# A change to a kernel

A Trainium2 kernel in raw Bass for eight cores. Each change is traced through the code before it is run; then its result is given, and at the end why.

## The inputs

From the reference program:

~~~python
kernel_name = 'mk_prb_d1_jaxref_1024_a71427'
def setup_inputs(seed: int = 0):
    np.random.seed(seed)
    _w = jnp.asarray
    def _L0_attn_setup():
        import jax, jax.numpy as jnp
        import numpy as np
        H = 1024
        NH = 16
        HD = H // NH
        key = jax.random.key(seed)
        ks = jax.random.split(key, 9)
        s = 0.02
        return {'hidden_states': jax.random.normal(ks[0], (2, 2048, H), dtype=jnp.float32), 'Wq': jax.random.normal(ks[1], (H, H), dtype=jnp.float32) * s, 'bq': jnp.zeros((H,), dtype=jnp.float32), 'Wk': jax.random.normal(ks[2], (H, H), dtype=jnp.float32) * s, 'bk': jnp.zeros((H,), dtype=jnp.float32), 'Wv': jax.random.normal(ks[3], (H, H), dtype=jnp.float32) * s, 'bv': jnp.zeros((H,), dtype=jnp.float32), 'Wo': jax.random.normal(ks[4], (H, H), dtype=jnp.float32) * s, 'bo': jnp.zeros((H,), dtype=jnp.float32)}
    _L0_attn_in = _L0_attn_setup()
    def _L0_ffn_setup():
        import jax, jax.numpy as jnp
        import numpy as np
        B, N, D = (4, 2048, 1024)
        SPARSITY = 0.01
        key = jax.random.key(seed)
        k1, k2, k3 = jax.random.split(key, 3)
        x = jax.random.normal(k1, (B, N, D), dtype=jnp.float32)
        spatial = jax.random.normal(k2, (D, D), dtype=jnp.float32) * 0.02
        freq = jnp.fft.fft(spatial, axis=-1)
        k = int(D * SPARSITY)
        mag = jnp.abs(freq)
        kth = jax.lax.top_k(mag, k)[0][:, -1:]
        w_sparse = jnp.where(mag >= kth, freq, 0.0 + 0j)
        bias = jax.random.normal(k3, (D,), dtype=jnp.float32) * 0.01
        return {'x': x, 'w_freq_real': jnp.real(w_sparse).astype(jnp.float32), 'w_freq_imag': jnp.imag(w_sparse).astype(jnp.float32), 'bias': bias}
    _L0_ffn_in = _L0_ffn_setup()
    _d = {
        "L0_attn_hidden_states": _L0_attn_in["hidden_states"],
        "L0_attn_Wq": _L0_attn_in["Wq"],
        "L0_attn_bq": _L0_attn_in["bq"],
        "L0_attn_Wk": _L0_attn_in["Wk"],
        "L0_attn_bk": _L0_attn_in["bk"],
        "L0_attn_Wv": _L0_attn_in["Wv"],
        "L0_attn_bv": _L0_attn_in["bv"],
        "L0_attn_Wo": _L0_attn_in["Wo"],
        "L0_attn_bo": _L0_attn_in["bo"],
        "L0_ffn_w_freq_real": _L0_ffn_in["w_freq_real"],
        "L0_ffn_w_freq_imag": _L0_ffn_in["w_freq_imag"],
        "L0_ffn_bias": _L0_ffn_in["bias"],
    }
    _x0 = _d["L0_attn_hidden_states"]
    _d["L0_attn_hidden_states"] = jax.random.normal(jax.random.fold_in(jax.random.key(seed), 1), (8, 4096, 1024), dtype=_x0.dtype)
    del _x0
    return _d
~~~

## The kernel

This version passes the check below. Parts that the changes do not touch are left out, as marked.

~~~python
import contextlib
import numpy as np
import concourse.bass as bass
import concourse.mybir as mybir
from concourse.bass_utils import run_bass_kernel_spmd
F32 = mybir.dt.float32
F16 = mybir.dt.float16
AF = mybir.ActivationFunctionType
ALU = mybir.AluOpType
T = 4096
D = 1024
NPAIR = 8
NG = 64
NST = 16
NSTEP = NG * NST
# ... lines 16 to 31 stand in the diff
        self.con_ord = {}
        self.where = {}
        self.bank = {}
        self.before = {}
        self.last_bank = 1
        self.holder = [None, None]
# ... lines 38 to 47 stand in the diff
        self.where[kind] = j
        self.bank[j] = 1 - self.last_bank
        if kind[0] != "Z":
            self.last_bank = self.bank[j]
        self.before[j] = self.holder[self.bank[j]]
        self.holder[self.bank[j]] = j
        return j
    def _end(self, j):
        if self.jobs[j][0] != "Z":
# ... lines 57 to 74 stand in the diff
            if d == 0:
                if g + 2 < NG:
                    first.append(("Q", g + 2))
                if p < 7:
# ... lines 79 to 90 stand in the diff
                credit -= self.cost(kind)
                here.append((now, at))
                at += 1
# ... lines 94 to 105 stand in the diff
        self._end(self.z_last)
        if now is not None:
            self._end(now)
            self.tail.append(now)
        for kind in back + [("O", 56 + i) for i in range(8)]:
# ... lines 111 to 123 stand in the diff
    nc = bass.Bass("TRN2", target_bir_lowering=False)
    x_d = nc.dram_tensor("x", [T, D], F32, kind="ExternalInput").ap()
    wq_d = nc.dram_tensor("wq", [128, 8, 1024], F32, kind="ExternalInput").ap()
    wk_d = nc.dram_tensor("wk", [128, 8, 1024], F32, kind="ExternalInput").ap()
    wv_d = nc.dram_tensor("wv", [128, 4, 2048], F32, kind="ExternalInput").ap()
    wo_d = nc.dram_tensor("wo", [128, 8, 1024], F32, kind="ExternalInput").ap()
    bqk_d = nc.dram_tensor("bqkT", [128, 16], F32, kind="ExternalInput").ap()
    bo_d = nc.dram_tensor("bo_row", [1, D], F32, kind="ExternalInput").ap()
    fb_d = nc.dram_tensor("fb_row", [1, D], F32, kind="ExternalInput").ap()
# ... lines 133 to 140 stand in the diff
    out_d = nc.dram_tensor("out", [T, D], F32, kind="ExternalOutput").ap()
    part_d = nc.dram_tensor("part_scr", [64, 128, 512], F32, kind="Internal").ap()
    def sb(name, cols, dt=F16):
        return nc.alloc_sbuf_tensor(name, [128, cols], dt).ap()
    XNT = sb("xnt", 8 * T)
    SL = sb("slots", 9 * 4096)
    KB = sb("kbuf", 2 * 4096)
    QB = sb("qbuf", 3 * 512)
    PB = sb("pbuf", NP * 2048)
    PSB = sb("psum_p", 2 * 2048)
    WKB = sb("wkb", 2 * 1024)
    WQB = sb("wqb", 2 * 1024)
    WVB = sb("wvb", 2048)
    XH = sb("xh", 3 * 512, F32)
    RT = sb("rt", 512, F32)
    R16 = sb("r16", 16, F32)
    BVB = sb("bvb", 512)
    BZ = sb("bz", 1024)
    EB = sb("ebt", 128)
    ID = sb("identt", 128)
# ... lines 161 to 169 stand in the diff
    def ot(p):
        return slot(8 if p == 0 else p - 1)
    def pbuf(s):
        return PB[:, (s % NP) * 2048:(s % NP + 1) * 2048]
    def psb(g):
        return PSB[:, (g % 2) * 2048:(g % 2 + 1) * 2048]
    def qbuf(g):
        return QB[:, (g % 3) * 512:(g % 3 + 1) * 512]
    def kbuf(p):
# ... lines 179 to 202 stand in the diff
        s_wo = sem("wo_in")
        s_hl = [sem(f"half_in{i}") for i in range(3)]
        s_hs = [sem(f"half_out{i}") for i in range(3)]
        s_ms = sem("memsets")
        s_st = sem("stats")
        s_rs = sem("rstd")
# ... lines 209 to 219 stand in the diff
        s_add = sem("adds")
        s_z = sem("sums")
        s_nrm = sem("norm")
        s_fil = sem("filler")
        s_con2 = sem("consumed")
        blk = stack.enter_context(nc.Block())
        def adds_at(s):
            g, d = divmod(s, NST)
            return g * (NST - 1) + max(d, 1)
        @blk.tensor
# ... lines 230 to 278 stand in the diff
                if i == 0 and plan.before[j] is not None:
                    te.wait_ge(s_con2, plan.con_ord[plan.before[j]] + 1)
                end = i == plan.n_slots(kind) - 1
                if kind[0] == "K":
# ... lines 283 to 286 left out
                    mm = te.matmul(b, w, XNT[:, i * T + tb * 512:i * T + (tb + 1) * 512],
                                   start=(i == 0), stop=end)
                elif kind[0] == "Q":
                    p, tb = divmod(kind[1], 8)
# ... lines 291 to 293 left out
                    mm = te.matmul(b, w, XNT[:, i * T + tb * 512:i * T + (tb + 1) * 512],
                                   start=(i == 0), stop=end)
                elif kind[0] == "V":
                    v, tt = kind[1:]
                    if i == 0 and tt == 0:
                        te.wait_ge(s_wv, (v + 1) * 48)
                    t, k = 2 * tt + i // 8, i % 8
                    mm = te.matmul(b[:, (i // 8) * 256:(i // 8 + 1) * 256],
                                   XNT[:, k * T + t * 128:k * T + (t + 1) * 128],
                                   WVB[:, k * 256:(k + 1) * 256],
                                   start=(k == 0), stop=(k == 7), skip_group_check=True)
# ... lines 305 to 317 stand in the diff
                        te.wait_ge(s_wo, 16)
                        te.wait_ge(s_nrm, 3 * (57 + t // 4))
                    mm = te.matmul(b, ot(i)[:, t * 128:(t + 1) * 128],
                                   XNT[:, i * T + h * 512:i * T + (h + 1) * 512],
# ... lines 322 to 340 stand in the diff
                te.matmul(b[:, 0:512], k[0:64, kc * 128:(kc + 1) * 128], q[0:64, :],
                          start=True, stop=True)
                te.matmul(b[:, 512:1024], k[64:128, kc * 128:(kc + 1) * 128], q[64:128, :],
                          start=True, stop=True, tile_position=(64, 0)).then_inc(s_sc, 1)
            def values(u):
                g, kc = divmod(u, 32)
                p = pair_of(g)
# ... lines 348 to 355 stand in the diff
                          skip_group_check=True)
                mm = te.matmul(b[64:128, :], v[:, 64:128], e[:, 512:1024], start=(kc == 0),
                               stop=(kc == 31), tile_position=(0, 64), skip_group_check=True)
                if u % 2 == 1:
                    mm.then_inc(s_pv, 1)
            def sums(j):
                g = jobs[j][1]
                b, e = pf[plan.bank[j]], psb(g)
                te.wait_ge(s_con2, plan.con_ord[plan.before[j]] + 1)
                te.wait_ge(s_add, adds_at(NST * g + NST - 1))
                te.matmul(b[0:64, :], ONE, e[:, 0:512], start=True, stop=False, skip_group_check=True)
                te.matmul(b[64:128, :], ONE, e[:, 512:1024], start=True, stop=False,
                          tile_position=(0, 64), skip_group_check=True)
                te.matmul(b[0:64, :], ONE, e[:, 1024:1536], start=False, stop=True,
# ... lines 370 to 390 stand in the diff
                for i in range(at if j == now else 0, 8):
# ... lines 392 to 426 stand in the diff
                    sc.wait_ge(s_add, adds_at(s - NP))
# ... lines 428 to 470 stand in the diff
                if kind[0] == "K":
                    p, tb = kind[1:]
                    op = v.tensor_scalar(kbuf(p)[:, tb * 512:(tb + 1) * 512], b,
                                         BQK[:, 8 + p:9 + p], None, ALU.add)
                elif kind[0] == "Q":
                    p = kind[1] // 8
                    op = v.tensor_scalar(qbuf(kind[1]), b, BQK[:, p:p + 1], None, ALU.add)
                elif kind[0] == "V":
                    g2, tt = kind[1:]
                    dst = SL[:, 2 * g2 * 4096:(2 * g2 + 2) * 4096].rearrange(
# ... lines 481 to 496 stand in the diff
                v.wait_ge(s_z, g + 1)
                v.transpose(RT, pf[plan.bank[j]]).then_inc(s_con2, 1)
                v.wait_ge(s_con2, plan.con_ord[j] + 1)
# ... lines 500 to 502 left out
                            R16.unsqueeze(2).to_broadcast([128, 16, 32])).then_inc(s_nrm, 1)
                v.wait_ge(s_nrm, 3 * g + 2)
# ... lines 505 to 511 stand in the diff
                    if g >= 2:
                        v.wait_ge(s_z, g - 1)
                    v.tensor_tensor(psb(g), pbuf(s - 1), pbuf(s), ALU.add).then_inc(s_add, 1)
                elif d > 1:
# ... lines 516 to 525 stand in the diff
            for j in plan.tail:
                consume(j)
# ... lines 528 to 536 stand in the diff
                src = rows(x_d, r) if r < 64 else part_d[r - 64]
# ... lines 538 to 543 stand in the diff
                if r + 2 < 128:
                    load(r + 2)
                dst = part_d[r] if r < 64 else rows(out_d, r - 64)
                kind = ("F", r) if r < 64 else ("O", r - 64)
                sp.wait_ge(s_con2, plan.con_ord[plan.where[kind]] + 1)
                sp.dma_start(out=dst, in_=xh(r)).then_inc(s_hs[r % 3], 16)
            for b in range(3):
                sp.wait_ge(s_hs[b], len(range(b, 128, 3)) * 16)
        @blk.gpsimd
# ... lines 553 to 564 stand in the diff
                gp.dma_start(out=WKB[:, (p % 2) * 1024:(p % 2 + 1) * 1024],
                             in_=wk_d[:, p, :]).then_inc(s_wk[p % 2], 16)
            def load_wq(p):
                if p >= 2:
                    gp.wait_ge(s_fil, fil(("Q", 8 * (p - 2) + 7)))
                gp.dma_start(out=WQB[:, (p % 2) * 1024:(p % 2 + 1) * 1024],
                             in_=wq_d[:, p, :]).then_inc(s_wq[p % 2], 16)
            def load_wv(j):
# ... lines 573 to 602 stand in the diff
                if p in (1, 3):
                    load_wv((p + 3) // 2)
            gp.wait_ge(s_fil, max(fil(("Q", 57)), fil(("V", 3, 15)), fil(("K", 7, 7)), fil(("F", 63))))
            gp.dma_start(out=XNT.rearrange("p (j t) -> p j t", j=8)[:, :, 0:1024],
# ... lines 607 to 620 stand in the diff
           L0_attn_bk, L0_attn_Wv, L0_attn_bv, L0_attn_Wo, L0_attn_bo,
# ... lines 622 to 630 stand in the diff
    bv = np.asarray(L0_attn_bv, f).reshape(4, 1, 256)
    shared = {
        "wq": by_column(L0_attn_Wq, 8), "wk": by_column(L0_attn_Wk, 8),
        "wv": by_column(L0_attn_Wv, 4),
        "wo": np.ascontiguousarray(np.asarray(L0_attn_Wo, f).T.reshape(8, 128, D).transpose(1, 0, 2)),
        "bqkT": bqkT,
        "bo_row": np.asarray(L0_attn_bo, f).reshape(1, D),
        "fb_row": np.asarray(L0_ffn_bias, f).reshape(1, D),
        "bv_row": np.ascontiguousarray(np.broadcast_to(bv, (4, 2, 256)).reshape(4, 512)),
        "wr": np.ascontiguousarray(np.asarray(L0_ffn_w_freq_real, f)
                                   .reshape(8, 128, 8, 128).transpose(1, 2, 0, 3).reshape(128, 8, 1024)),
        "wi": np.ascontiguousarray(np.asarray(L0_ffn_w_freq_imag, f)
                                   .reshape(8, 128, 8, 128).transpose(1, 2, 0, 3).reshape(128, 8, 1024)),
# ... lines 644 to 646 left out
    for b in range(8):
        m = dict(shared)
        m["x"] = np.ascontiguousarray(x[b])
        in_maps.append(m)
    nc = build_nc()
    res = run_bass_kernel_spmd(nc, in_maps, core_ids=list(range(8)))
    out = np.stack([res.results[b]["out"] for b in range(8)], axis=0)
    return out.astype(np.float32)
~~~

## The check

Each version is built for the chip and then run in the instruction-level simulator with its race detector on. The run must end, and the outputs must be finite and agree with the reference within bounds. A version can fail by a data race, a semaphore race, a deadlock, NaN or inf, wrong values, a read of memory that it has not written, or a refusal by the build. The simulator fills memory that was never written with NaN and refuses most reads of bytes that still belong to an earlier tile.

## Change 1, to the kernel above

~~~diff
--- before.py
+++ after.py
@@ -16,16 +16,25 @@
 NTT = T // 128
 NP = 5
 LN64 = float(np.log(64.0))
-SLOTS_A_STEP = 2.35
+SLOTS_A_STEP = 2.6
 SLOTS_LAST = 3.0
+CREDIT_MAX = 3.5
+CHORE_A_STEP = 0.7
+FIRST_F = 20
 def pair_of(g):
     return g // 8
+def d1_kinds(cp):
+    return [("D1", cp + 2 * c, a) for a in range(8) for c in range(2)]
+def d2_kinds(r):
+    return [("D2", r, b, pp) for b in range(2) for pp in range(2)]
 class Plan:
     def __init__(self):
         self.jobs = []
         self.head = []
         self.slots = []
         self.done = []
+        self.chores = []
+        self.chore_ord = {}
         self.z_at = {}
         self.tail = []
         self.fil_ord = {}
@@ -38,10 +47,10 @@
         self._build()
     @staticmethod
     def n_slots(kind):
-        return {"V": 16, "F": 9}.get(kind[0], 8)
+        return {"V": 16, "F": 9, "D1": 4, "D2": 8}.get(kind[0], 8)
     @staticmethod
     def cost(kind):
-        return 0.5 if kind[0] == "V" else 1.0
+        return 0.5 if kind[0] in ("V", "D2") else 1.0
     def _begin(self, kind):
         self.jobs.append(kind)
         j = len(self.jobs) - 1
@@ -57,18 +66,50 @@
             self.fil_ord[j] = len(self.fil_ord)
         self.con_ord[j] = len(self.con_ord)
     def _build(self):
-        for kind in ([("K", 0, b) for b in range(8)] + [("Q", 0), ("Q", 1)]
-                     + [("V", 0, b) for b in range(16)]):
-            j = self._begin(kind)
-            self._end(j)
-            self.head.append(j)
-        back = [("V", 1, b) for b in range(16)]
-        back += [("F", r) for r in range(28)]
+        for b in range(8):
+            here = []
+            for kind in ([("K", 0, b)] + ([("Q", b)] if b < 2 else [])
+                         + [("V", 0, 2 * b), ("V", 0, 2 * b + 1)]):
+                j = self._begin(kind)
+                self._end(j)
+                here.append(j)
+            self.head.append(here)
+        todo = []
+        dft = []
+        for cp in range(2):
+            todo += [("U", cp, a, i) for a in range(8) for i in range(6 if cp else 4)]
+            dft += d1_kinds(cp)
+            for c in range(2):
+                todo += [("W", cp + 2 * c, i) for i in range(10)]
+                dft += d2_kinds(cp + 2 * c)
+        back = dft + [("V", 1, b) for b in range(16)]
+        back += [("F", r) for r in range(FIRST_F)]
         back += [("V", 2, b) for b in range(16)]
-        back += [("F", r) for r in range(28, 64)]
+        back += [("F", r) for r in range(FIRST_F, 64)]
         back += [("V", 3, b) for b in range(16)]
         first = []
-        now, at, credit = None, 0, 0.0
+        ended_at, chore_at = {}, {}
+        now, at, credit, time = None, 0, 0.0, 0.0
+        def job_ready(kind, s):
+            if kind[0] == "D1":
+                cp = kind[1] % 2
+                return chore_at.get(("U", cp, kind[2], 5 if cp else 3), s) < s
+            if kind[0] == "D2":
+                return chore_at.get(("W", kind[1], 9), s) < s
+            return True
+        def chore_ready(c, s):
+            if c[0] == "U":
+                if c[2] >= 2:
+                    need = [("D1", c[1], c[2] - 2), ("D1", c[1] + 2, c[2] - 2)]
+                else:
+                    need = d1_kinds(0)[-4:] if c[1] else []
+            else:
+                need = d1_kinds(c[1] % 2)
+                if c[1] >= 2:
+                    need = need + d2_kinds(c[1] - 2)
+                elif c[1] == 1:
+                    need = need + d2_kinds(2)
+            return all(ended_at.get(k, s) < s for k in need)
         for s in range(NSTEP):
             g, d = divmod(s, NST)
             p, qs = divmod(g, 8)
@@ -79,12 +120,24 @@
                     first.append(("K", p + 1, qs))
             if p == 7 and qs >= 1 and d == 4:
                 back += [("O", 8 * (qs - 1) + i) for i in range(8)]
-            credit = min(credit + (SLOTS_LAST if p == 7 else SLOTS_A_STEP), 3.5)
+            if s >= NST - 1:
+                credit = min(credit + (SLOTS_LAST if p == 7 else SLOTS_A_STEP), CREDIT_MAX)
+                time = min(time + CHORE_A_STEP, 1.5)
+            mine = []
+            while todo and chore_ready(todo[0], s) and time > 0.0:
+                c = todo.pop(0)
+                time -= 0.7 if c[0] == "W" and c[2] < 6 else 0.42
+                chore_at[c] = s
+                self.chore_ord[c] = len(self.chore_ord)
+                mine.append(c)
+            self.chores.append(mine)
             here, ended = [], []
             while now is not None or first or back:
                 if now is None:
-                    kind = first.pop(0) if first else back.pop(0)
-                    now, at = self._begin(kind), 0
+                    pick = first or back
+                    if not job_ready(pick[0], s):
+                        break
+                    now, at = self._begin(pick.pop(0)), 0
                 kind = self.jobs[now]
                 if credit < self.cost(kind):
                     break
@@ -94,12 +147,14 @@
                 if at == self.n_slots(kind):
                     self._end(now)
                     ended.append(now)
+                    ended_at[kind] = s
                     now = None
             self.slots.append(here)
             self.done.append(ended)
             if d == 0 and g >= 1:
                 self.z_at[s] = self._begin(("Z", g - 1))
                 self._end(self.z_at[s])
+        assert not todo
         assert now is None or self.jobs[now][0] == "O"
         self.open_at_end = (now, at)
         self.z_last = self._begin(("Z", NG - 1))
@@ -111,13 +166,13 @@
             j = self._begin(kind)
             self._end(j)
             self.tail.append(j)
-        step_of = {j: s for s, ended in enumerate(self.done) for j in ended}
+        self.ended_at = ended_at
         for g in range(2, NG):
-            assert step_of[self.where[("Q", g)]] < NST * g - 2
+            assert ended_at[("Q", g)] < NST * g - 2
         for p in range(1, 8):
-            assert step_of[self.where[("K", p, 7)]] < 8 * NST * p - 2
+            assert ended_at[("K", p, 7)] < 8 * NST * p - 2
         for v in range(1, 4):
-            assert step_of[self.where[("V", v, 15)]] < 16 * NST * v - 2
+            assert ended_at[("V", v, 15)] < 16 * NST * v - 2
 def build_nc():
     plan = Plan()
     jobs = plan.jobs
@@ -133,8 +188,7 @@
     bv_d = nc.dram_tensor("bv_row", [4, 512], F32, kind="ExternalInput").ap()
     wr_d = nc.dram_tensor("wr", [128, 8, 1024], F32, kind="ExternalInput").ap()
     wi_d = nc.dram_tensor("wi", [128, 8, 1024], F32, kind="ExternalInput").ap()
-    c_d = nc.dram_tensor("cmat", [128, 8192], F16, kind="ExternalInput").ap()
-    s_d = nc.dram_tensor("smat", [128, 8192], F16, kind="ExternalInput").ap()
+    tw_d = nc.dram_tensor("twid", [128, 6144], F16, kind="ExternalInput").ap()
     ident_d = nc.dram_tensor("ident", [128, 128], F16, kind="ExternalInput").ap()
     eb_d = nc.dram_tensor("eb", [128, 128], F16, kind="ExternalInput").ap()
     one_d = nc.dram_tensor("ones", [128, 64], F16, kind="ExternalInput").ap()
@@ -161,9 +215,9 @@
     ONE = sb("onest", 64)
     BQK = sb("bqkt", 16, F32)
     ST = sb("st", 2 * 12, F32)
-    MV = sb("mv", 4 * 2, F32)
-    LNV = sb("lnv", 4, F32)
-    RSTD = sb("rstd", 4, F32)
+    MV = sb("mv", 8 * 2, F32)
+    LNV = sb("lnv", 8, F32)
+    RSTD = sb("rstd", 8, F32)
     EPSB = sb("epsb", 1, F32)
     def slot(i):
         return SL[:, i * 4096:(i + 1) * 4096]
@@ -179,24 +233,38 @@
         return KB[:, (p % 2) * 4096:(p % 2 + 1) * 4096]
     def xh(r):
         return XH[:, (r % 3) * 512:(r % 3 + 1) * 512]
-    CM, SM, MM = SL[:, 2 * 4096:4 * 4096], SL[:, 4 * 4096:6 * 4096], SL[:, 6 * 4096:8 * 4096]
-    GR, GN = KB, SL[:, 0:8192]
-    x_a, x_b = slot(8).bitcast(F32), PSB.bitcast(F32)
-    XT = [x_a[:, 0:1024], x_a[:, 1024:2048], x_b[:, 0:1024], x_b[:, 1024:2048]]
-    XN = [PB[:, 0:1024], PB[:, 1024:2048]]
-    WF = [[PB[:, 2048 + b * 3072 + i * 1024:2048 + b * 3072 + (i + 1) * 1024] for i in range(3)]
-          for b in range(2)]
+    MM = SL[:, 6 * 4096:8 * 4096]
+    GB = SL[:, 2 * 4096:4 * 4096]
+    TMP = SL[:, 4 * 4096:4 * 4096 + 2048]
+    TW = SL[:, 4 * 4096 + 2048:6 * 4096]
+    WS = WVB.rearrange("p (m q c) -> p m q c", m=2, q=4)
+    xh16 = XH.bitcast(F16)
+    EO = [xh16[:, i * 512:(i + 1) * 512] for i in range(2)]
+    UB = xh16[:, 1024:3072]
+    x_a = SL[:, 2 * 4096:5 * 4096].bitcast(F32)
+    XT = [x_a[:, i * 1024:(i + 1) * 1024] for i in range(6)]
+    XN = [SL[:, 5 * 4096 + i * 1024:5 * 4096 + (i + 1) * 1024] for i in range(4)]
+    def ub(c, a):
+        return UB[:, ((a % 2) * 2 + c) * 512:((a % 2) * 2 + c + 1) * 512]
+    def tw(r, cc):
+        return TW[:, (2 * r + cc) * 768:(2 * r + cc + 1) * 768]
+    def gq(c, q):
+        return GB[:, c * 4096 + q * 1024:c * 4096 + (q + 1) * 1024]
+    def vq(c, rho):
+        return {0: gq(c, 0), 1: TMP[:, 0:1024], 2: gq(c, 1), 3: TMP[:, 1024:2048]}[rho]
+    def part(ap, m):
+        return ap.rearrange("p (c m k) -> p m c k", c=2, m=2)[:, m]
     ps = [nc.alloc_psum_tensor(f"pS{i}", [128, 1024], F32).ap() for i in range(2)]
     po = [nc.alloc_psum_tensor(f"pO{i}", [128, 512], F32).ap() for i in range(2)]
     pf = [nc.alloc_psum_tensor(f"pF{i}", [128, 512], F32).ap() for i in range(2)]
-    ptr = [p.bitcast(F16) for p in po]
+    ptr = po[1].bitcast(F16)
     with contextlib.ExitStack() as stack:
         def sem(name):
             return stack.enter_context(nc.semaphore(name))
         s_con = sem("consts_in")
-        s_cs = sem("dft_in")
-        s_x = [sem(f"x_in{i}") for i in range(4)]
-        s_w = [sem(f"wf_in{i}") for i in range(2)]
+        s_tw = sem("twiddles_in")
+        s_x = [sem(f"x_in{i}") for i in range(6)]
+        s_w = sem("wf_in")
         s_wk = [sem(f"wk_in{i}") for i in range(2)]
         s_wq = [sem(f"wq_in{i}") for i in range(2)]
         s_wv = sem("wv_in")
@@ -209,11 +277,9 @@
         s_xn = sem("xn")
         s_tp = sem("transposed")
         s_xt = sem("xnt")
-        s_nw = sem("neg_wi")
-        s_f1 = sem("dft1")
-        s_g1 = sem("dft1_out")
-        s_f2 = sem("dft2")
-        s_m = sem("dft2_out")
+        s_dft = sem("dft_sums")
+        s_id = sem("identity_in")
+        s_bz = sem("bias_rows_in")
         s_sc = sem("scores")
         s_ex = sem("exps")
         s_pv = sem("pv")
@@ -230,49 +296,13 @@
         def _(te):
             def transposes(t):
                 te.wait_ge(s_xn, t + 1)
-                if t >= 2:
-                    te.wait_ge(s_xt, t - 1)
+                if t >= 1:
+                    te.wait_ge(s_xt, t)
                 for j in range(8):
-                    last = te.transpose(ptr[t % 2][:, j * 128:(j + 1) * 128],
-                                        XN[t % 2][:, j * 128:(j + 1) * 128], ID)
+                    at = 512 * (j % 2) + j // 2
+                    last = te.transpose(ptr[:, j * 128:(j + 1) * 128],
+                                        XN[t % 4][:, at:at + 509:4], ID)
                 last.then_inc(s_tp, 1)
-            te.wait_ge(s_con, 6 * 16)
-            te.wait_ge(s_cs, 32)
-            for hu in range(32):
-                i, kh = divmod(hu, 2)
-                a, h = divmod(i, 2)
-                wr, wi, nwi = WF[a % 2]
-                if h == 0 and kh == 0:
-                    te.wait_ge(s_w[a % 2], (a // 2 + 1) * 32)
-                    te.wait_ge(s_nw, a + 1)
-                if kh == 0 and i >= 2:
-                    te.wait_ge(s_g1, 2 * (i - 1))
-                b = ps[i % 2]
-                for k in range(kh * 4, kh * 4 + 4):
-                    col = k * 1024 + h * 512
-                    c, s_ = CM[:, col:col + 512], SM[:, col:col + 512]
-                    w0, w1, w2 = (w[:, k * 128:(k + 1) * 128] for w in (wr, wi, nwi))
-                    te.matmul(b[:, 0:512], w0, c, start=(k == 0), stop=False)
-                    te.matmul(b[:, 512:1024], w0, s_, start=(k == 0), stop=False)
-                    te.matmul(b[:, 0:512], w1, s_, start=False, stop=(k == 7))
-                    last = te.matmul(b[:, 512:1024], w2, c, start=False, stop=(k == 7))
-                last.then_inc(s_f1, 1)
-                transposes(hu)
-            for i in range(16):
-                a, h = divmod(i, 2)
-                if i == 0:
-                    te.wait_ge(s_g1, 32)
-                if i >= 4:
-                    te.wait_ge(s_m, i - 3)
-                b = ps[(i // 2) % 2][:, (i % 2) * 512:(i % 2 + 1) * 512]
-                for k in range(8):
-                    col = k * 1024 + h * 512
-                    row = k * 1024 + a * 128
-                    te.matmul(b, GR[:, row:row + 128], CM[:, col:col + 512],
-                              start=(k == 0), stop=False)
-                    last = te.matmul(b, GN[:, row:row + 128], SM[:, col:col + 512],
-                                     start=False, stop=(k == 7))
-                last.then_inc(s_f2, 1)
             def filler(j, i):
                 kind = jobs[j]
                 b = pf[plan.bank[j]]
@@ -305,13 +335,33 @@
                 elif kind[0] == "F":
                     t, h = divmod(kind[1], 2)
                     if i == 0 and kind[1] == 0:
-                        te.wait_ge(s_m, 16)
+                        te.wait_ge(s_con2, plan.con_ord[plan.where[("D2", 3, 1, 1)]] + 1)
                     if i < 8:
                         mm = te.matmul(b, XNT[:, i * T + t * 128:i * T + (t + 1) * 128],
                                        MM[:, i * 1024 + h * 512:i * 1024 + (h + 1) * 512],
                                        start=(i == 0), stop=False)
                     else:
                         mm = te.matmul(b, EB, BZ[:, h * 512:(h + 1) * 512], start=False, stop=True)
+                elif kind[0] == "D1":
+                    r, a = kind[1:]
+                    m, cc = divmod(i, 2)
+                    if i == 0:
+                        te.wait_ge(s_tw, 16)
+                        te.wait_ge(s_dft, plan.chore_ord[("U", r % 2, a, 5 if r % 2 else 3)] + 1)
+                    u = ub(r // 2, a)
+                    mm = te.matmul(b, u[:, (2 * m + cc) * 128:(2 * m + cc + 1) * 128],
+                                   tw(r, cc)[:, m * 256:m * 256 + 512], start=(i == 0), stop=end)
+                elif kind[0] == "D2":
+                    r, nb, pp = kind[1:]
+                    h, i2 = divmod(i, 4)
+                    m, cc = divmod(i2, 2)
+                    if i == 0:
+                        te.wait_ge(s_dft, plan.chore_ord[("W", r, 9)] + 1)
+                    v = vq(r // 2, 2 * pp + h)
+                    col = cc * 512 + m * 256 + nb * 128
+                    mm = te.matmul(b[:, h * 256:(h + 1) * 256], v[:, col:col + 128],
+                                   tw(2 * pp + h, cc)[:, m * 256:(m + 1) * 256],
+                                   start=(i2 == 0), stop=(i2 == 3), skip_group_check=True)
                 else:
                     t, h = divmod(kind[1], 2)
                     if i == 0:
@@ -322,19 +372,15 @@
                                    start=(i == 0), stop=end)
                 if end:
                     mm.then_inc(s_fil, 1)
-            te.wait_ge(s_ms, 1)
-            te.wait_ge(s_xt, NTT)
-            te.wait_ge(s_m, 16)
-            for j in plan.head:
-                for i in range(plan.n_slots(jobs[j])):
-                    filler(j, i)
             def scores(u):
                 g, kc = divmod(u, 32)
                 p = pair_of(g)
                 if kc == 0:
                     te.wait_ge(s_con2, plan.con_ord[plan.where[("Q", g)]] + 1)
-                    if g % 8 == 0:
+                    if g % 8 == 0 and g > 0:
                         te.wait_ge(s_con2, plan.con_ord[plan.where[("K", p, 7)]] + 1)
+                if g == 0 and kc % 4 == 0:
+                    te.wait_ge(s_con2, plan.con_ord[plan.where[("K", 0, kc // 4)]] + 1)
                 if u >= 2:
                     te.wait_ge(s_ex, u - 1)
                 k, q, b = kbuf(p), qbuf(g), ps[u % 2]
@@ -348,8 +394,12 @@
                 if kc == 0:
                     if g >= 2:
                         te.wait_ge(s_nrm, 3 * (g - 1))
-                    if g % 16 == 0:
+                    if g % 16 == 0 and g > 0:
                         te.wait_ge(s_con2, plan.con_ord[plan.where[("V", p // 2, 15)]] + 1)
+                    if g == 1:
+                        te.wait_ge(s_xt, NTT)
+                if g == 0 and kc % 2 == 0:
+                    te.wait_ge(s_con2, plan.con_ord[plan.where[("V", 0, kc // 2)]] + 1)
                 v, b = slot(p)[:, kc * 128:(kc + 1) * 128], po[g % 2]
                 e = pbuf(u // 2)[:, (u % 2) * 1024:(u % 2 + 1) * 1024]
                 te.matmul(b[0:64, :], v[:, 0:64], e[:, 0:512], start=(kc == 0), stop=(kc == 31),
@@ -370,21 +420,42 @@
                           skip_group_check=True)
                 te.matmul(b[64:128, :], ONE, e[:, 1536:2048], start=False, stop=True,
                           tile_position=(0, 64), skip_group_check=True).then_inc(s_z, 1)
-            scores(0)
-            scores(1)
-            for s in range(NSTEP):
+            def step(s):
                 if s + 1 < NSTEP:
                     scores(2 * s + 2)
                 for j, i in plan.slots[s]:
                     filler(j, i)
                 if s + 1 < NSTEP:
                     scores(2 * s + 3)
-                else:
+                elif s >= 0:
                     te.wait_ge(s_ex, 2 * NSTEP)
-                values(2 * s)
-                values(2 * s + 1)
+                if s >= 0:
+                    values(2 * s)
+                    values(2 * s + 1)
                 if s in plan.z_at:
                     sums(plan.z_at[s])
+            te.wait_ge(s_id, 16)
+            for t in range(4):
+                transposes(t)
+            te.wait_ge(s_con, 3 * 16)
+            te.wait_ge(s_bz, 2 * 16)
+            for b in range(8):
+                for j in plan.head[b]:
+                    for i in range(plan.n_slots(jobs[j])):
+                        filler(j, i)
+                if b == 0:
+                    scores(0)
+                    scores(1)
+                else:
+                    step(2 * b - 1)
+                if b < 7:
+                    transposes(4 * b + 4)
+                step(2 * b)
+                if b < 7:
+                    for t in range(4 * b + 5, 4 * b + 8):
+                        transposes(t)
+            for s in range(15, NSTEP):
+                step(s)
             now, at = plan.open_at_end
             sums(plan.z_last)
             for j in plan.tail:
@@ -392,35 +463,21 @@
                     filler(j, i)
         @blk.scalar
         def _(sc):
-            sc.dma_start(out=CM, in_=c_d).then_inc(s_cs, 16)
-            sc.dma_start(out=SM, in_=s_d).then_inc(s_cs, 16)
+            sc.dma_start(out=ID, in_=ident_d).then_inc(s_id, 16)
+            sc.dma_start(out=EB, in_=eb_d).then_inc(s_con, 16)
+            sc.dma_start(out=ONE, in_=one_d).then_inc(s_con, 16)
+            sc.dma_start(out=BQK, in_=bqk_d).then_inc(s_con, 16)
             def rstd(t):
-                c = t % 4
+                c = t % 8
                 sc.wait_ge(s_st, 3 * (t + 1))
                 sc.activation(LNV[:, c:c + 1], MV[:, 2 * c + 1:2 * c + 2], AF.Ln,
                               bias=EPSB).then_inc(s_rs, 1)
                 sc.wait_ge(s_rs, 2 * t + 1)
-                if t >= 4:
-                    sc.wait_ge(s_xn, t - 3)
+                if t >= 8:
+                    sc.wait_ge(s_xn, t - 7)
                 sc.activation(RSTD[:, c:c + 1], LNV[:, c:c + 1], AF.Exp,
                               scale=-0.5).then_inc(s_rs, 1)
-            def neg(a):
-                sc.wait_ge(s_w[a % 2], (a // 2 + 1) * 32)
-                sc.activation(WF[a % 2][2], WF[a % 2][1], AF.Copy, scale=-1.0).then_inc(s_nw, 1)
-            sc.wait_ge(s_ms, 2)
-            rstd(0)
-            neg(0)
-            neg(1)
-            for t in range(NTT):
-                if t + 1 < NTT:
-                    rstd(t + 1)
-                if t % 4 == 3 and 2 <= t // 4 + 1 < 8:
-                    neg(t // 4 + 1)
-                sc.wait_ge(s_tp, t + 1)
-                sc.activation(XNT.rearrange("p (j t) -> p j t", j=8)[:, :, t * 128:(t + 1) * 128],
-                              ptr[t % 2].rearrange("p (j t) -> p j t", j=8),
-                              AF.Copy).then_inc(s_xt, 1)
-            for u in range(2 * NSTEP):
+            def exps(u):
                 s = u // 2
                 if u % 2 == 0 and s >= NP:
                     sc.wait_ge(s_pv, s - NP + 1)
@@ -428,43 +485,38 @@
                 sc.wait_ge(s_sc, u + 1)
                 sc.activation(pbuf(s)[:, (u % 2) * 1024:(u % 2 + 1) * 1024], ps[u % 2], AF.Exp,
                               bias=-LN64, scale=0.125).then_inc(s_ex, 1)
+            sc.wait_ge(s_ms, 2)
+            rstd(0)
+            rstd(1)
+            for t in range(NTT):
+                if t + 2 < NTT:
+                    rstd(t + 2)
+                sc.wait_ge(s_tp, t + 1)
+                sc.activation(XNT.rearrange("p (j t) -> p j t", j=8)[:, :, t * 128:(t + 1) * 128],
+                              ptr.rearrange("p (j t) -> p j t", j=8),
+                              AF.Copy).then_inc(s_xt, 1)
+                if t % 4 == 3:
+                    exps(t - 3)
+                    exps(t - 2)
+                elif t % 4 == 0 and t >= 4:
+                    exps(t - 2)
+                    exps(t - 1)
+            for u in range(30, 2 * NSTEP):
+                exps(u)
         @blk.vector
         def _(v):
             v.memset(BZ, 0.0).then_inc(s_ms, 1)
             v.memset(EPSB, 1e-5).then_inc(s_ms, 1)
             def stats(t):
-                x, c = XT[t % 4], t % 4
-                v.wait_ge(s_x[t % 4], (t // 4 + 1) * 16)
+                x, c = XT[t % 6], t % 8
+                v.wait_ge(s_x[t % 6], (t // 6 + 1) * 16)
                 o = ST[:, (t % 2) * 12:(t % 2 + 1) * 12]
                 v.bn_stats(o[:, 0:6], x[:, 0:512]).then_inc(s_st, 1)
                 v.bn_stats(o[:, 6:12], x[:, 512:1024]).then_inc(s_st, 1)
                 v.wait_ge(s_st, 3 * t + 2)
-                if t >= 4:
-                    v.wait_ge(s_rs, 2 * (t - 3))
+                if t >= 8:
+                    v.wait_ge(s_xn, t - 7)
                 v.bn_aggr(MV[:, 2 * c:2 * c + 2], o).then_inc(s_st, 1)
-            stats(0)
-            for t in range(NTT):
-                c = t % 4
-                if t + 1 < NTT:
-                    stats(t + 1)
-                v.wait_ge(s_rs, 2 * t + 2)
-                if t >= 2:
-                    v.wait_ge(s_tp, t - 1)
-                v.tensor_scalar(XN[t % 2], XT[t % 4], MV[:, 2 * c:2 * c + 1], RSTD[:, c:c + 1],
-                                ALU.subtract, ALU.mult).then_inc(s_xn, 1)
-                if t % 2 == 1:
-                    i = t // 2
-                    a, h = divmod(i, 2)
-                    col = a * 1024 + h * 512
-                    v.wait_ge(s_f1, 2 * i + 2)
-                    v.tensor_copy(GR[:, col:col + 512], ps[i % 2][:, 0:512]).then_inc(s_g1, 1)
-                    v.tensor_copy(GN[:, col:col + 512], ps[i % 2][:, 512:1024]).then_inc(s_g1, 1)
-            for i in range(16):
-                a, h = divmod(i, 2)
-                v.wait_ge(s_f2, i + 1)
-                v.tensor_scalar_mul(MM[:, a * 1024 + h * 512:a * 1024 + (h + 1) * 512],
-                                    ps[(i // 2) % 2][:, (i % 2) * 512:(i % 2 + 1) * 512],
-                                    1.0 / D).then_inc(s_m, 1)
             def consume(j):
                 kind, b = jobs[j], pf[plan.bank[j]]
                 v.wait_ge(s_fil, plan.fil_ord[j] + 1)
@@ -481,16 +533,67 @@
                         "p (r k c) -> p k r c", r=2, k=32)[:, 2 * tt:2 * tt + 2]
                     op = v.tensor_tensor(dst, b.rearrange("p (k r c) -> p k r c", k=2, r=2),
                                          BVB.rearrange("p (k r c) -> p k r c", k=2, r=2), ALU.add)
+                elif kind[0] == "D1":
+                    r, a = kind[1:]
+                    q, cc = divmod(a, 2)
+                    op = v.tensor_copy(gq(r // 2, q)[:, cc * 512:(cc + 1) * 512], b)
+                elif kind[0] == "D2":
+                    r, nb, pp = kind[1:]
+                    jm = 2 * r + nb
+                    dst = MM[:, jm * 1024:(jm + 1) * 1024].rearrange(
+                        "p (k r) -> p r k", r=4)[:, 2 * pp:2 * pp + 2]
+                    op = v.tensor_scalar_mul(dst, b.rearrange("p (r k) -> p r k", r=2), 1.0 / D)
                 else:
                     r = kind[1] + (64 if kind[0] == "O" else 0)
                     v.wait_ge(s_hl[r % 3], (r // 3 + 1) * 16)
                     op = v.tensor_tensor(xh(r), b, xh(r), ALU.add)
                 op.then_inc(s_con2, 1)
-            v.wait_ge(s_con, 6 * 16)
-            for j in plan.head:
-                if jobs[j] == ("V", 0, 0):
-                    v.wait_ge(s_wv, 48)
-                consume(j)
+            def chore(c):
+                n = plan.chore_ord[c]
+                if n >= 1:
+                    v.wait_ge(s_dft, n)
+                if c[0] == "U":
+                    cp, a, i = c[1:]
+                    if i == 0:
+                        v.wait_ge(s_w, 32 * (8 * cp + a + 1))
+                    if i < 2:
+                        if i == 0 and (cp or a >= 2):
+                            prev = ("D1", cp + 2, a - 2) if a >= 2 else ("D1", 2, 6 + a)
+                            v.wait_ge(s_fil, plan.fil_ord[plan.where[prev]] + 1)
+                        op = v.tensor_tensor(EO[i].rearrange("p (m c) -> p m c", m=2),
+                                             WS[:, :, i], WS[:, :, i + 2],
+                                             ALU.subtract if cp else ALU.add)
+                    elif cp == 0:
+                        op = v.tensor_tensor(ub(i - 2, a), EO[0], EO[1],
+                                             ALU.subtract if i == 3 else ALU.add)
+                    else:
+                        k, m = divmod(i - 2, 2)
+                        op = v.tensor_tensor(ub(k, a)[:, m * 256:(m + 1) * 256],
+                                             EO[0][:, m * 256:(m + 1) * 256],
+                                             EO[1][:, (1 - m) * 256:(2 - m) * 256],
+                                             ALU.add if k == m else ALU.subtract)
+                else:
+                    r, i = c[1:]
+                    k = r // 2
+                    t0, t1 = TMP[:, 0:1024], TMP[:, 1024:2048]
+                    if i == 0 and r:
+                        prev = ("D2", {2: 0, 1: 2, 3: 1}[r], 1, 1)
+                        v.wait_ge(s_fil, plan.fil_ord[plan.where[prev]] + 1)
+                    if i == 0:
+                        v.wait_ge(s_con2, plan.con_ord[plan.where[("D1", r % 2 + 2, 7)]] + 1)
+                    if i < 4:
+                        lo, hi = gq(k, i // 2), gq(k, i // 2 + 2)
+                        op = v.tensor_tensor(hi if i % 2 else (t1 if i else t0), lo, hi,
+                                             ALU.subtract if i % 2 else ALU.add)
+                    elif i < 6:
+                        op = v.tensor_tensor(gq(k, i - 4), t0, t1,
+                                             ALU.subtract if i == 5 else ALU.add)
+                    else:
+                        w, m = divmod(i - 6, 2)
+                        op = v.tensor_tensor(part((t1 if w else t0), m), part(gq(k, 2), m),
+                                             part(gq(k, 3), 1 - m),
+                                             ALU.add if w == m else ALU.subtract)
+                op.then_inc(s_dft, 1)
             def norm(j):
                 g = jobs[j][1]
                 p, qs = divmod(g, 8)
@@ -505,7 +608,7 @@
                 v.wait_ge(s_pv, NST * (g + 1))
                 v.tensor_tensor(ot(p)[:, qs * 512:(qs + 1) * 512], po[g % 2], RT,
                                 ALU.mult).then_inc(s_nrm, 1)
-            for s in range(NSTEP):
+            def add(s):
                 g, d = divmod(s, NST)
                 if d == 1:
                     v.wait_ge(s_ex, 2 * s + 2)
@@ -516,10 +619,32 @@
                     v.wait_ge(s_ex, 2 * s + 2)
                     v.wait_ge(s_add, adds_at(s) - 1)
                     v.tensor_tensor(psb(g), psb(g), pbuf(s), ALU.add).then_inc(s_add, 1)
+            for t in range(4):
+                stats(t)
+            v.wait_ge(s_con, 3 * 16)
+            for b in range(8):
+                if b < 7:
+                    stats(4 * b + 4)
+                    stats(4 * b + 5)
+                if b == 0:
+                    v.wait_ge(s_wv, 48)
+                for j in plan.head[b]:
+                    consume(j)
+                if b < 7:
+                    stats(4 * b + 6)
+                if b:
+                    add(2 * b - 1)
+                if b < 7:
+                    stats(4 * b + 7)
+                add(2 * b)
+            for s in range(15, NSTEP):
+                add(s)
                 for j in plan.done[s]:
                     if jobs[j][0] == "V" and jobs[j][2] == 0:
                         v.wait_ge(s_wv, (jobs[j][1] + 1) * 48)
                     consume(j)
+                for c in plan.chores[s]:
+                    chore(c)
                 if s in plan.z_at:
                     norm(plan.z_at[s])
             norm(plan.z_last)
@@ -528,9 +653,11 @@
         @blk.sync
         def _(sp):
             for t in range(NTT):
-                if t >= 4:
-                    sp.wait_ge(s_xn, t - 3)
-                sp.dma_start(out=XT[t % 4], in_=x_d[t * 128:(t + 1) * 128, :]).then_inc(s_x[t % 4], 16)
+                if t >= 6:
+                    sp.wait_ge(s_xn, t - 5)
+                sp.dma_start(out=XT[t % 6], in_=x_d[t * 128:(t + 1) * 128, :]).then_inc(s_x[t % 6], 16)
+            sp.wait_ge(s_tp, NTT)
+            sp.dma_start(out=TW, in_=tw_d).then_inc(s_tw, 16)
             def rows(d, r):
                 return d[(r // 2) * 128:(r // 2 + 1) * 128, (r % 2) * 512:(r % 2 + 1) * 512]
             def load(r):
@@ -538,6 +665,7 @@
                 if r >= 3:
                     sp.wait_ge(s_hs[r % 3], (r // 3) * 16)
                 sp.dma_start(out=xh(r), in_=src).then_inc(s_hl[r % 3], 16)
+            sp.wait_ge(s_fil, plan.fil_ord[plan.where[("D1", 3, 7)]] + 1)
             load(0)
             load(1)
             for r in range(128):
@@ -553,12 +681,21 @@
         def _(gp):
             def fil(kind):
                 return plan.fil_ord[plan.where[kind]] + 1
-            def load_wf(a):
-                if a >= 2:
-                    gp.wait_ge(s_f1, 4 * (a - 1))
-                    gp.wait_ge(s_nw, a - 1)
-                gp.dma_start(out=WF[a % 2][0], in_=wr_d[:, a, :]).then_inc(s_w[a % 2], 16)
-                gp.dma_start(out=WF[a % 2][1], in_=wi_d[:, a, :]).then_inc(s_w[a % 2], 16)
+            def load_wf(n):
+                if n == 0:
+                    gp.wait_ge(s_fil, fil(("V", 0, 15)))
+                else:
+                    cp, a = divmod(n - 1, 8)
+                    gp.wait_ge(s_dft, plan.chore_ord[("U", cp, a, 1)] + 1)
+                gp.dma_start(out=WVB[:, 0:1024], in_=wr_d[:, n % 8, :]).then_inc(s_w, 16)
+                gp.dma_start(out=WVB[:, 1024:2048], in_=wi_d[:, n % 8, :]).then_inc(s_w, 16)
+            def normed(t):
+                c = t % 8
+                gp.wait_ge(s_rs, 2 * t + 2)
+                if t >= 4:
+                    gp.wait_ge(s_tp, t - 3)
+                gp.tensor_scalar(XN[t % 4], XT[t % 6], MV[:, 2 * c:2 * c + 1], RSTD[:, c:c + 1],
+                                 ALU.subtract, ALU.mult).then_inc(s_xn, 1)
             def load_wk(p):
                 if p >= 2:
                     gp.wait_ge(s_fil, fil(("K", p - 2, 7)))
@@ -573,30 +710,29 @@
                 if j >= 1:
                     gp.wait_ge(s_fil, fil(("V", j - 1, 15)))
                     gp.wait_ge(s_con2, plan.con_ord[plan.where[("V", j - 1, 15)]] + 1)
+                if j == 1:
+                    gp.wait_ge(s_dft, plan.chore_ord[("U", 1, 7, 1)] + 1)
                 gp.dma_start(out=WVB, in_=wv_d[:, j, :]).then_inc(s_wv, 16)
                 for i in range(2):
                     gp.dma_start(out=BVB[:, i * 256:(i + 1) * 256],
                                  in_=bv_d[j:j + 1, i * 256:(i + 1) * 256].partition_broadcast(128)
                                  ).then_inc(s_wv, 16)
-            load_wf(0)
-            gp.dma_start(out=ID, in_=ident_d).then_inc(s_con, 16)
-            gp.dma_start(out=EB, in_=eb_d).then_inc(s_con, 16)
-            gp.dma_start(out=ONE, in_=one_d).then_inc(s_con, 16)
-            gp.dma_start(out=BQK, in_=bqk_d).then_inc(s_con, 16)
-            gp.wait_ge(s_ms, 1)
-            gp.dma_start(out=BZ[0:1, :], in_=bo_d).then_inc(s_con, 16)
-            gp.dma_start(out=BZ[1:2, :], in_=fb_d).then_inc(s_con, 16)
-            load_wf(1)
             load_wk(0)
             load_wq(0)
             load_wv(0)
+            gp.wait_ge(s_ms, 1)
+            gp.dma_start(out=BZ[0:1, :], in_=bo_d).then_inc(s_bz, 16)
+            gp.dma_start(out=BZ[1:2, :], in_=fb_d).then_inc(s_bz, 16)
             load_wk(1)
             load_wq(1)
-            for a in range(2, 8):
-                load_wf(a)
+            for t in range(NTT):
+                normed(t)
+            load_wk(2)
+            for n in range(16):
+                load_wf(n)
             load_wv(1)
             for p in range(7):
-                if p + 2 < 8:
+                if 3 <= p + 2 < 8:
                     load_wk(p + 2)
                 if p + 1 >= 2:
                     load_wq(p + 1)
@@ -607,14 +743,17 @@
                          in_=wo_d).then_inc(s_wo, 16)
     return nc
 def _host_constants():
-    j = np.arange(D, dtype=np.float64)
-    ang = 2.0 * np.pi * np.outer(j, j) / D
-    def tiled(m):
-        return np.ascontiguousarray(
-            m.astype(np.float32).astype(np.float16).reshape(8, 128, D).transpose(1, 0, 2).reshape(128, 8 * D))
+    m = np.arange(256, dtype=np.float64)
+    tw = np.zeros((4, 2, 128, 768), np.float64)
+    for r in range(4):
+        for cc in range(2):
+            dd = np.arange(128, dtype=np.float64) + 128 * cc
+            ang = 2.0 * np.pi * np.outer(dd, 4 * m + r) / D
+            tw[r, cc] = np.concatenate([np.cos(ang), np.sin(ang), -np.cos(ang)], axis=1)
     eb = np.zeros((128, 128), np.float16)
     eb[0:2, :] = 1.0
-    return {"cmat": tiled(np.cos(ang)), "smat": tiled(np.sin(ang)),
+    return {"twid": np.ascontiguousarray(
+                tw.astype(np.float32).astype(np.float16).transpose(2, 0, 1, 3).reshape(128, 6144)),
             "ident": np.eye(128, dtype=np.float16), "eb": eb,
             "ones": np.ones((128, 64), np.float16)}
 def kernel(L0_attn_hidden_states, L0_attn_Wq, L0_attn_bq, L0_attn_Wk,
@@ -622,9 +761,11 @@
            L0_ffn_w_freq_real, L0_ffn_w_freq_imag, L0_ffn_bias):
     f = np.float32
     x = np.ascontiguousarray(np.asarray(L0_attn_hidden_states, f))
+    j, q = np.divmod(np.arange(D), 128)
+    feature = 4 * ((j % 2) * 128 + q) + j // 2
     def by_column(w, n):
         return np.ascontiguousarray(
-            np.asarray(w, f).T.reshape(8, 128, n, D // n).transpose(1, 2, 0, 3).reshape(128, n, 8 * D // n))
+            np.asarray(w, f).T[feature].reshape(8, 128, n, D // n).transpose(1, 2, 0, 3).reshape(128, n, 8 * D // n))
     bqkT = np.ascontiguousarray(np.concatenate(
         [np.asarray(L0_attn_bq, f).reshape(8, 128).T,
          np.asarray(L0_attn_bk, f).reshape(8, 128).T], axis=1))
~~~

### Trace

1. The diff in order.
- Constants and `Plan`: `SLOTS_A_STEP` is 2.6. New kinds D1/D2 use the pf banks, and vector chores U/W count on `s_dft`. `head` becomes eight groups: K(0,b), Q(b) for b<2, V(0,2b), V(0,2b+1).
- DRAM: `cmat`/`smat` become `twid` [128,6144].
- SBUF: `LNV`/`RSTD` go to eight columns and `MV` to 16. XT becomes six tiles in slots 2–4 and XN four in slot 5. GB, TMP, TW and MM lie in slots 2–7, EO/UB in `XH`, WS in `WVB`.
- PSUM: `ptr` becomes a single view of `po[1]`.
- Semaphores: `s_tw`, `s_x` x6, one `s_w`, `s_dft`, `s_id`, `s_bz` are new; `s_cs`, `s_nw`, `s_f1`, `s_g1`, `s_f2`, `s_m` go.
- TensorE: the DFT prologue goes. The block with `te.wait_ge(s_ms, 1)`, `te.wait_ge(s_xt, NTT)`, `te.wait_ge(s_m, 16)` goes too. Transposes, head and the first fifteen steps are interleaved.
- ScalarE, VectorE: same interleaving. Sync: XT loads six deep, TW load, `load(0)` held behind D1(3,7). GpSimd: normalisation and reloads of `WVB`. Host: twiddles and a permuted feature order.

2. Normalisation ring. `stats(t)` waits `s_x[t % 6] >= (t // 6 + 1) * 16`; Sync reloads XT[t%6] after `s_xn >= t-5`, which is normed(t-6). Each `s_x[i]` therefore has one load in flight. `bn_aggr` for t=8 waits `s_xn >= 1`, so MV column 0 has been read. RSTD waits the same count. `normed(t)` waits `s_rs >= 2t+2` and, for t>=4, `s_tp >= t-3`, so XN[t%4] has been transposed. Operands are SBUF only, legal for GpSimd. This closes.

3. Transposes. `at = 512 * (j % 2) + j // 2`, and the largest slice is 515:1024:4, 128 columns. Eight outputs of 128 fp16 fill `po[1]`, 2 KiB. For t>=1 `te.wait_ge(s_xt, t)` means the copy of tile t-1 has left `ptr` before tile t overwrites it. `values` for g=0 writes `po[0]`, and g=1 waits `s_xt >= NTT`. The bank use closes.

4. XNT in the head: who orders its reads? The writer is ScalarE:
`sc.wait_ge(s_tp, t + 1)`, then an activation into XNT columns `t * 128:(t + 1) * 128`, `.then_inc(s_xt, 1)`.
TensorE runs `transposes(0)` to `transposes(3)`, whose last wait is `s_xt >= 3`. It then has `te.wait_ge(s_con, 3 * 16)`, `te.wait_ge(s_bz, 2 * 16)` and group 0.
K(0,0) reads `XNT[:, i * T + tb * 512:i * T + (tb + 1) * 512]` with tb=0, that is tokens 0..511, tiles 0..3. Tile 3 is the one that raises `s_xt` to 4. The question is whether any wait demands 4.

5. Candidates. `s_con` counts three constant DMAs on the scalar queue and `s_bz` two bias rows; neither follows copy 3. The `s_con2` wait at i==0 depends on an earlier job's consumption, and K(0,0) is the first job of all. Could a consumption carry copy 3 later on? VectorE consumes after `s_fil` and after `stats(4)`, `stats(5)`, which wait on x loads; none of these waits on copy 3. The old `te.wait_ge(s_xt, NTT)` covered this and is deleted. The next `s_xt` wait is in `transposes(4)`, after the whole group and `scores(0)`, `scores(1)`.

6. Four lines of the K branch and three of the Q branch are left out, unchanged from a version in which every XNT tile was already waited for. The V branch is fully printed: for V(0,1) it reads `XNT[:, k * T + t * 128:...]` with t=2,3, and its only own wait is `s_wv` at tt==0. So on the printed lines neither tile 3 read is ordered.

7. Middle and last trips. For b=1 the preceding order is transposes(4), step(0), transposes(5), (6), (7). The last wait is `s_xt >= 7`, while K(0,1) reads tokens 512..1023, tiles 4..7, which needs 8. Could exps help? step(0) reaches `s_ex` through exps 0..1, which ScalarE issues at t=3, before copy 7. For b=7 the last wait is `s_xt >= 31`, and K(0,7) reads tile 31, needing 32. Every group misses exactly its last tile. ScalarE's copy must follow the same transpose that TensorE has just issued, so the matmul and copy run on separate engines with nothing between them. The Trainium skill calls the engines independent processors that synchronise only through semaphores. This is an unordered write and read of XNT bytes.

8. Does a deadlock come earlier? ScalarE at copy 3 first needs rstd(5), hence stats(5), which VectorE issues before consuming group 0. Copy 4 needs rstd(6); stats(6) follows that consumption, which needs the group's matmuls and the `s_con` and `s_wv` loads. Copy 7 needs rstd(9), and stats(9) stands before group 1 is consumed. Exps 4,5 follow copy 7 and match `scores(4)`, `scores(5)` in step(1). At the end exps 28,29 follow copy 31, and step(14) needs just those for `scores(30)`, `scores(31)` and its values. No cycle is found.

9. DFT weights. load_wf(n) for n>=1 waits for U(...,1) of n-1, which already needed `s_w >= 32*n`; two loads never overlap on `s_w`. `load_wf(0)` waits V(0,15). UB reuse waits on the older D1. W(0) waits D1(2,7) consumed, and the plan holds W until all its D1 jobs have ended. MM in slots 6–7 is finished before F reads it: the F(0) wait names D2(3,1,1), last in `dft`. No earlier fault.

10. Overlays. TW covers SL[18432:24576], over the tail of XT and all of XN; its load waits `s_tp >= NTT`, so all reads are over. GB is written by D1 consumption, after the TW wait. `load(0)` into XH waits `s_fil` of D1(3,7), which is after the U chores that use EO and UB. These close.

11. SBUF. No large tensor is added: the growth is 4 float32 entries in LNV and RSTD and 8 in MV, so space does not decide.

12. Weighing. The build, bank ownership, DMA counts and interleaving hold on the printed lines. The missing `s_xt >= 4b+4` before each head group is met at the very first K(0,0) matmul and does not depend on schedule for the lack of order. If the matmul gets ahead, it also reads unwritten NaN bytes of tile 3, but the ordering fault itself comes from the code on every schedule. The forecast is a data race on XNT between ScalarE's copy and TensorE's read; unwritten memory is the alternative form.

Verdict before the run: it fails with a data race (chance of passing: 7 in 100).

### Result

The version read memory that it had not written, or went out of bounds.

~~~text
RuntimeError: Attempt to read data for sbuf tensor xnt (id: 6) accessed memory that's partially uninitialized
~~~

## Trying a fix

Steps 4 to 7 found it. The message's `xnt (id: 6)`, "partially uninitialized", is step 12's alternative form: each head group's last tile is unwaited, first tile 3 for K(0,0). The repair is `s_xt >= 4 * b + 4` before each group, which covers its K, Q and V jobs.

~~~diff
--- before.py
+++ after.py
@@ -441,4 +441,5 @@
             te.wait_ge(s_bz, 2 * 16)
             for b in range(8):
+                te.wait_ge(s_xt, 4 * b + 4)
                 for j in plan.head[b]:
                     for i in range(plan.n_slots(jobs[j])):
~~~

Group b reads tiles 4b to 4b+3, and the count 4b+4 follows the copy of the last one. The new risk is a cycle, but that copy needs only `stats(4b+5)`, issued before group b is consumed, and `exps(4b)` comes after the copy. At b = 7 the count 32 equals `NTT`. Left over is a second fault, hidden so far, in the DFT chores or a left-out line; their printed waits close. Chance of passing: 85 in 100.

The patched version passed the check.

The run confirms that the added wait removes the unwritten read and brings no deadlock; the patched version was not run on a chip. It cures the fault and gives up no overlap, because K(0,b), first in each group, reads all four tiles. The forecast's "needs only `stats(4b+5)`" is false: copy 4b+3 also waits `s_tp >= 4b+4`, and at b = 7 there is no `stats(33)`.

## Why change 1 failed

A read must follow its write, and only a semaphore orders two engines, as the architecture overview of the Trainium skill says. Before the change, `te.wait_ge(s_xt, NTT)` ahead of the whole head protected these matmuls. A chip would be harmed too: nothing holds the matmul until the copy lands, so it can multiply stale SBUF bytes (not run).

The trace in hindsight. The cause was found in steps 4 to 7, and the patched version bears it out; the kind of failure chosen in step 12 was wrong. It ranked the "data race on XNT" first and called unwritten memory "the alternative form". It gave no ground for expecting the race report before the read check.

The code pointed the other way for group 0. No earlier write of tile 3's columns of XNT exists. Between `transposes(3)` and the K matmul, TensorE has on the printed lines only the `s_con` and `s_bz` waits, while copy 3 must first wait for `s_tp >= 4`. Those two waits are probably met by then, since their DMAs are few and early, so the first overtaking read finds tile 3 never written.

Step 7's "needs 8" and "needing 32" agree with the repair's 4b+4, and step 8's finding of no cycle held with that wait added.

To carry over. When one full wait before a block is replaced by piecewise interleaving, compare, for every group, the highest tile it reads with the highest count its engine has waited for: tile n needs a count of n + 1, unless another wait, such as one on exps issued after its copy, carries it. If the tile's bytes have never been written before and the read is likely to overtake the write, expect the unwritten-read report; if the write may land first, a race report remains possible.
